# A change to a kernel

A Trainium2 kernel in raw Bass. Each change is traced through the code before it is run; then its result is given, and at the end why.

## The inputs

From the reference program:

~~~python
kernel_name = 'mk_decoder_postln_d1_seqx_r8_cc8c5e'
~~~

The reference program's inputs, by name, type and shape:

~~~text
x: float32 [32, 64, 256]
ctx_2048: float32 [32, 64, 256]
L0_attn_w_project: float32 [768, 256]
L0_attn_w_out: float32 [256, 256]
L0_xattn_Wq: float32 [64, 64]
L0_xattn_bq: float32 [64]
L0_xattn_Wk: float32 [64, 64]
L0_xattn_bk: float32 [64]
L0_xattn_Wv: float32 [64, 64]
L0_xattn_bv: float32 [64]
L0_xattn_Wo: float32 [64, 64]
L0_xattn_bo: float32 [64]
L0_ffn_w1: float32 [1024, 256]
L0_ffn_b1: float32 [1024]
L0_ffn_ln_g: float32 [1024]
L0_ffn_ln_b: float32 [1024]
L0_ffn_w2: float32 [256, 1024]
L0_ffn_b2: float32 [256]
~~~

## The kernel

This version passes the check below. Parts that the changes do not touch are left out, as marked.

~~~python
import itertools
from contextlib import ExitStack
import numpy as np
import concourse.bass as bass
from concourse import mybir
ALU = mybir.AluOpType
ACT = mybir.ActivationFunctionType
AXL = mybir.AxisListType
F32 = mybir.dt.float32
BF16 = mybir.dt.bfloat16
F16 = mybir.dt.float16
P = 128
D = 256
NPAIR = 16
SEQ = 64
SH, SD = 16, 16
XH, XC = 8, 8
INNER = 1024
# ... lines 19 to 46 left out
def build_layer(nc, x, xT, ctx, wpT, woT, xW, xB, rows, w1T, w2T, attn_tables, rotary_tables, out):
    with ExitStack() as outer:
        es = outer
        def sb(name, shape, dt=F32):
            return es.enter_context(nc.sbuf_tensor(name, shape, dt))
        def bank(name, dt=F32):
            return es.enter_context(nc.psum_tensor(name, [P, 2048 // (4 if dt == F32 else 2)], dt))
        def sem(name):
            return es.enter_context(nc.semaphore(name))
# ... lines 56 to 60 left out
        ident, mask = att_tab[:, 0:P], att_tab[:, P:P + SEQ]
# ... lines 62 to 75 left out
        gam, bet, b1r = (row_tab[:, D + INNER * k:D + INNER * (k + 1)] for k in range(3))
# ... lines 77 to 106 left out
        EARLY = 4
        HLO = sb("HLO", [P, EARLY, INNER])
# ... lines 109 to 112 left out
        f_ps, f_sb, xb2 = event("f_ps"), sem("f_sb"), event("xb2")
# ... lines 114 to 172 left out
        W_SUM, W_TOTAL, W_ROUND = 2, 6, 7
# ... lines 174 to 191 left out
        def u_transpose(pe, i, ps):
            wait(pe, u_sb, i, 1)
            for u in range(2):
                for b in range(2):
                    q = 2 * u + b
                    last = nc.tensor.transpose(ps[:, P * q:P * q + P], US[:, b, P * u:P * u + P], ident)
            last.then_inc(ut_ps.sem, 1)
        def att_transpose(pe, i, ps):
            wait(pe, u_nrm, i, 2)
            for u in range(2):
                last = nc.tensor.transpose(ps[:, P * u:P * u + P], AN[:, u].rearrange("p b c -> p (b c)"), ident)
# ... lines 203 to 282 left out
        def f_done(v):
            return 2 * (v + 1) if v < EARLY else EARLY + v + 1
# ... lines 285 to 315 left out
        def _(sp):
# ... lines 317 to 402 left out
            def body(i):
# ... lines 404 to 425 left out
                if W_TOTAL <= i.v < W_TOTAL + 4:
                    load_rows(i.v - W_TOTAL)
# ... lines 428 to 432 left out
        def _(pe):
# ... lines 434 to 468 left out
            def transpose_p(a):
                wait(pe, s_norm, a, 1)
                for g in range(2):
                    ps = use(g_b[2 - g], pt_sb, a, g + 1)
                    for j in range(4):
                        h = 2 * (4 * g + j)
                        last = nc.tensor.transpose(ps[:, P * j:P * j + P],
                                                   SP[:, h:h + 2, :].rearrange("p h s -> p (h s)"), ident)
# ... lines 477 to 531 left out
            def max_transpose(i, b, g):
                ps = use(g_b[g], mt_sb, i, 2 * b + 2)
                wait(pe, mx_red, i, 8 * b + 8)
                nc.tensor.matmul(ps[0:16, 0:P], MX[:, b].rearrange("p e h u -> p (e h u)"), ident,
# ... lines 536 to 560 left out
                                            VA[:, i.p, sc, b].rearrange("p h c -> p (h c)")[:, own:own + 32],
                                            PB[:, (2 * m + j % 2) % 4, j // 2, :],
                                            start=s4 == 0 and sc == 0, stop=s4 == 1 and sc == 1)
                last.then_inc(pv.sem, 1)
            def pv_step(v, m):
                late = int(v >= NPAIR - 2)
                return 16 * v + 2 * m + 2 + late
            def weight_total(g):
                use(g_b[g], Event(s_wq, 0), Pair(0, 0), 1)
                pe.wait_ge(s_wabs, 8)
                pe.wait_ge(s_late, NLATE)
                nc.tensor.matmul(g_b[g][:, 0:8], ones[:], wsum[:].rearrange("p k c -> p (k c)"), start=True, stop=True).then_inc(s_wtot, 1)
            def early_product(v):
                pe.wait_ge(s_tsb, batch_of(v) + 1)
                if v == 0:
                    wait(pe, mx_red, Pair(0, NPAIR - 1), 16)
                for c in range(2):
                    if v > 0:
                        pe.wait_ge(f_sb, f_done(v - 1) - 1 + c)
                    m = first_half(pe, v, c, mx_b[c][:, :])
                m.then_inc(f_ps.sem, 1)
            def idle_products(n):
                for _ in range(n):
                    nc.tensor.matmul(u_b[:, :], identb[:], maskb[:].rearrange("p h s -> p (h s)"), start=True, stop=True)
            pe.wait_ge(ld_wp, 16)
            def body(i):
                prev, nxt, j, a = i.plus(-1), i.plus(1), i.plus(2), i.plus(3)
                for s in range(16):
                    ahead, n = tile_at(i, s + AHEAD)
                    if real(ahead):
                        max_ready(ahead, n)
                        max_head(ahead, n, 0)
                    if real(i):
                        exp_ready(i, s)
                        exp_head(i, s, 0)
                    if real(ahead):
                        max_head(ahead, n, 1)
                    if real(i):
                        exp_head(i, s, 1)
                    if real(prev) and pv_step(prev.v, 7) == 16 * i.v + s:
                        pv_quad(prev, 7)
                    if s == 1 and fresh(a):
                        qk_proj(a, g_b[2])
                    if s == 2 and real(i):
                        max_transpose(i, 1, 0)
                    if s == (2 if i.v >= 0 else 5) and real(j):
                        rotary_proj("q", g_b[1], j)
                    if s == 3 and real(prev):
                        u_transpose(pe, prev, use(g_b[2], u_nrm, prev, 2))
                    if s == 4 and fresh(a):
                        scores(a)
                    if s == 5 and real(prev):
                        att_transpose(pe, prev, use(g_b[2], at_sb, prev, 1))
                    if s == 7 and real(nxt):
                        xv_proj(nxt)
                    if s == 9 and fresh(a):
                        rotary_proj("k", g_b[2], a)
                    if s == 9 and real(prev):
                        x_out_proj(pe, prev, use(g_b[1], ln2, prev, 1))
                    if s == 10 and real(nxt):
                        max_transpose(nxt, 0, 0)
                    if s == 12 and real(i.plus(4)):
                        v_proj(i.plus(4), g_b[0])
                    if s == (12 if i.v >= 0 else 8) and real(a):
# ... lines 625 to 631 stand in the diff
                    if i.v < 0:
                        idle_products({2: 1, 3: 1, 4: 1, 6: 2, 10: 1, 13: 1, 14: 1, 15: 1}.get(s, 0))
                    for n, (turn, step) in enumerate(T_STEPS):
                        if i.v == turn and s == step:
                            pe.wait_ge(s_tab, 4)
                            numbers_transpose(pe, n, use(g_b[2], Event(s_tsb, 0), Pair(0, 0), n + 1)[:, :].bitcast(F16))
                    if i.v == NPAIR - 1 and s in F_STEPS:
                        early_product(F_STEPS.index(s))
                    for m in range(7):
                        if real(i) and pv_step(i.v, m) == 16 * i.v + s:
                            pv_quad(i, m)
            def prologue():
                p0, p1, p2 = (Pair(0, n) for n in range(3))
                qk_proj(p0, g_b[2])
                pe.wait_ge(ld_wv, 16)
                v_proj(p0, mx_b[0])
                rotary_proj("k", e_b[0], p0)
                pe.wait_ge(s_tab, 3)
                scores(p0)
                qk_proj(p1, g_b[2])
                pe.wait_ge(s_init, NINIT)
                idle_products(12)
                transpose_p(p0)
                idle_products(2)
                self_pv(p0)
                idle_products(2)
                out_proj(p0)
                idle_products(2)
                scores(p1)
                v_proj(p1, mx_b[0])
                rotary_proj("q", mx_b[1], p0)
                rotary_proj("k", e_b[1], p1)
                qk_proj(p2, g_b[2])
                idle_products(5)
                transpose_p(p1)
                idle_products(2)
                self_pv(p1)
                idle_products(2)
                out_proj(p1)
                idle_products(2)
# ... lines 672 to 677 stand in the diff
        @block.scalar
        def _(act):
            def qk_copy(a, bank):
                wait(act, qk_ps, a, 1)
                if has(a, 1):
                    wait(act, sc_ps, a.plus(-1), 1)
                    for c in range(2):
                        wait(act, km[c], a.plus(-1), 1)
                nc.scalar.activation(QK[:].rearrange("p c t -> p (c t)"), bank[:, :], ACT.Copy).then_inc(qk_sb.sem, 1)
            def v_copy(a, bank):
                wait(act, vs_ps, a, 1)
                if has(a, 1):
                    act.wait_ge(crossed, 32 * a.v)
                    wait(act, ao_ps, a.plus(-1), 1)
                nc.scalar.activation(VS[:], bank[:, 0:D], ACT.Copy).then_inc(vs_sb.sem, 1)
                for b in range(2):
                    rows = slice(SEQ * b, SEQ * b + SEQ)
                    nc.scalar.activation(VM[rows, b].rearrange("p (j e f) -> p j e f", e=2, f=SD)[:, :, b],
                                         bank[rows, 0:D].rearrange("p (j e f) -> p j e f", e=2, f=SD)[:, :, b],
                                         ACT.Copy).then_inc(vs_sb.sem, 1)
            def self_exp(a, r):
                wait(act, sc_sub, a, 4 - r)
                part_r = SP[:].rearrange("p (c r k) s -> p c r (k s)", c=2, r=2)[:, :, r]
                nc.scalar.activation(part_r, part_r, ACT.Exp, scale=SD ** -0.5).then_inc(s_exp.sem, 1)
            def pt_copy(a):
                for g in range(2):
                    wait(act, pt_ps, a, g + 1)
                    if has(a, 1):
                        wait(act, ao_ps, a.plus(-1), 1)
                    nc.scalar.activation(PT[:, 4 * g:4 * g + 4, :].rearrange("p j t -> p (j t)"),
                                         g_b[2 - g][:, :], ACT.Copy).then_inc(pt_sb.sem, 1)
            def ao_copy(a):
                wait(act, ao_ps, a, 1)
                if has(a, 1):
                    wait(act, op_ps, a.plus(-1), 1)
                nc.scalar.activation(AO[:].rearrange("p c t -> p (c t)"), g_b[2][:, 0:D], ACT.Copy).then_inc(ao_sb.sem, 1)
            def mt_copy(i, b, g):
                wait(act, mt_ps, i, b + 1)
                before = i.plus(b - 1)
                if b == 1 or has(i, 1):
                    act.wait_ge(mrow[before.ring][1 - b], NMROW * (before.rounds + 1))
                nc.scalar.activation(MR[0:16, :], g_b[g][0:16, 0:P], ACT.Copy, scale=-1.0).then_inc(mt_sb.sem, 1)
            def exp_tile(i, n):
                wait(act, e_ps, i, n + 1)
                if has(i, 1) or n >= 4:
                    act.wait_ge(pv.sem, 8 * i.v + n // 2 - 1)
                nc.scalar.activation(PB[:, n % 4].rearrange("p e t -> p (e t)"), e_b[n % 2][:, :], ACT.Exp,
                                     scale=XC ** -0.5).then_inc(e_sb.sem, 1)
            def u_copy(i):
                wait(act, pv, i, 8)
                if has(i, 1):
                    wait(act, ut_ps, i.plus(-1), 1)
                nc.scalar.activation(US[:].rearrange("p s t -> p (s t)"), u_b[:, :], ACT.Copy).then_inc(u_sb.sem, 1)
            def norm1(a):
                wait(act, ln1, a, 6)
                nc.scalar.activation(XALL[:, a.v, :], Y1[:], ACT.Identity, bias=rs1[:, 2:3], scale=rs1[:, 1:2]).then_inc(ln1.sem, 1)
            def xv_copy(v):
                wait(act, xv_ps, v, 1)
                if has(v, 2):
                    wait(act, pv, v.plus(-2), 8)
                act.wait_ge(s_ones, 2)
                nc.scalar.activation(VA[:, v.p].rearrange("p s b h c -> p (s b) h c")[:, :, :, 0:XC],
                                     g_b[1][:, 0:D].rearrange("p (q h c) -> p q h c", q=4, h=XH),
                                     ACT.Copy).then_inc(xv_sb.sem, 1)
# ... lines 742 to 850 left out
        def _(dve):
# ... lines 852 to 898 left out
            def mt_low(i, b, g):
                wait(dve, mt_sb, i, 2 * b + 1)
                nc.vector.scalar_tensor_tensor(out=MR[32:48, :], in0=g_b[g][0:16, 0:P], scalar=-1.0, in1=MR[0:16, :],
                                               op0=ALU.mult, op1=ALU.subtract).then_inc(mt_sb.sem, 1)
            def weight_clip(n, step):
                w, q, k, c = WEIGHTS[n]
                cols = slice(512 * c, 512 * c + 512)
                if step == 0:
                    dve.wait_ge(s_wround, n + 1)
                    nc.vector.tensor_scalar(w[:, cols], w[:, cols], ROUND, 1.0, ALU.subtract, ALU.min).then_inc(s_wclip, 1)
                else:
                    dve.wait_ge(s_wclip, 4 * (n // 2) + n % 2 + 1)
                    nc.vector.tensor_scalar(q[:].rearrange("p k n -> p (k n)")[:, cols], w[:, cols],
                                            -1.0, None, ALU.max).then_inc(s_wclip, 1)
            def early_bias(v):
                wait(dve, f_ps, Pair(0, v), 1)
                dve.wait_ge(ld_rows, 16 * 4)
                for c in range(2):
                    cols = slice(512 * c, 512 * c + 512)
                    nc.vector.scalar_tensor_tensor(out=HLO[:, v, cols], in0=mx_b[c][:, :], scalar=deq1[:, v:v + 1],
                                                   in1=b1r[:, cols], op0=ALU.mult, op1=ALU.add).then_inc(f_sb, 1)
            def weight_scale():
                dve.wait_ge(s_wtot, 1)
                nc.vector.tensor_reduce(wtot[:], g_b[2][:, 0:8].rearrange("p (k c) -> p k c", k=2), AXL.X, ALU.add).then_inc(s_wq, 1)
                dve.wait_ge(s_wq, 1)
                nc.vector.tensor_scalar(wmean[:], wtot[:], 1.0 / (D * INNER), 1e-5, ALU.mult, ALU.max).then_inc(s_wq, 1)
                dve.wait_ge(s_wq, 2)
                nc.vector.reciprocal(winv[:], wmean[:]).then_inc(s_wq, 1)
            ones_rows(nc.vector, 1)
            dve.wait_ge(ld_att, 16)
            for r in range(2):
                own = slice(HALF * r, HALF * r + HALF)
                nc.vector.tensor_copy(identb[own, :].rearrange("p (b t) -> p b t", b=2),
                                      ident[own, own].unsqueeze(1).broadcast_to([HALF, 2, HALF])).then_inc(s_tab, 1)
            nc.vector.tensor_copy(maskb[:], mask.unsqueeze(1).broadcast_to([P, 8, SEQ])).then_inc(s_tab, 1)
            def body(i):
                prev, nxt, j, a = i.plus(-1), i.plus(1), i.plus(2), i.plus(3)
                for s in range(16):
                    ahead, n = tile_at(i, s + AHEAD)
                    if real(ahead):
                        max_tile(ahead, n)
                    if s == 2 and real(i):
                        mt_low(i, 1, 0)
                    if s == (2 if i.v >= 0 else 5) and real(j):
                        rotate("q", g_b[1], j)
                    if s == 3 and real(prev):
                        u_norm(dve, prev, 2)
                    if s == 4 and fresh(a):
                        row_max(a, 1)
                        row_max(a, 0)
                        minus_max(a, 1)
                    if s == 7 and fresh(a):
                        minus_max(a, 0)
                    if s == (9 if i.v >= 0 else 4) and real(a):
                        self_sum(a)
                    if s == 9 and real(a) and not fresh(a):
                        rotate("k", e_b[1], a)
                    if s == 10 and real(nxt):
                        mt_low(nxt, 0, 0)
                    if s == 10 and fresh(a):
                        rotate("k", g_b[2], a)
                    if s == 10 and real(prev):
                        norm2_stats(dve, prev, 1)
                    if s == 14 and real(prev):
# ... lines 963 to 969 stand in the diff
                    if s in (5, 6, 7, 8) and i.v in (NPAIR - 3, NPAIR - 1):
                        factor(dve, i.v // (NPAIR - 1), s - 5)
                    if i.v == NPAIR - 1 and s - 1 in F_STEPS:
                        early_bias(F_STEPS.index(s - 1))
                    if s == 1 and W_ROUND <= i.v - 1 < W_ROUND + 4:
                        for step in range(2):
                            for piece in range(2):
                                weight_clip(2 * (i.v - 1 - W_ROUND) + piece, step)
            def prologue():
                p0, p1, p2 = (Pair(0, n) for n in range(3))
                k_mask(dve, nc.vector, p0, 0, km)
                row_max(p0, 1)
                row_max(p0, 0)
                minus_max(p0, 1)
                minus_max(p0, 0)
                rotate("k", e_b[0], p0)
                self_sum(p0)
                self_norm(dve, nc.vector, p0)
                nc.vector.tensor_copy(identh[:], ident).then_inc(s_tab, 1)
                norm1_stats(p0)
                row_max(p1, 1)
                row_max(p1, 0)
                minus_max(p1, 1)
                minus_max(p1, 0)
                rotate("q", mx_b[1], p0)
                self_sum(p1)
                self_norm(dve, nc.vector, p1)
                rotate("k", e_b[1], p1)
                norm1_stats(p1)
                row_max(p2, 1)
                row_max(p2, 0)
                minus_max(p2, 1)
                minus_max(p2, 0)
            prologue()
            bodies(dve, body)
        @block.gpsimd
        def _(pool):
            for t, v in ((epsc, EPS), (half, -0.5)):
                nc.gpsimd.memset(t[:], v).then_inc(s_init, 1)
            nc.gpsimd.memset(VM[:], 0.0).then_inc(s_init, 1)
            for half_cols, v in ((0, 1.0), (1, 0.0)):
                nc.gpsimd.memset(VA[:].rearrange("p a s b h (z c) -> p (a s b h) z c", z=2)[:, :, half_cols], v).then_inc(s_ones, 1)
            for t, v in ((ones, 1.0), (halves, -0.5), (rnd, ROUND), (rnd16, ROUND16), (nrnd16, -OFF16)):
                nc.gpsimd.memset(t[:], v).then_inc(s_late, 1)
            pool.wait_ge(s_ones, 2)
            pool.wait_ge(s_late, NLATE)
            pool.wait_ge(s_init, NINIT)
            ones_rows(nc.gpsimd, 0)
            pool.wait_ge(s_pad[0], 2)
            pool.wait_ge(ld_att, 16)
            def prologue():
                p0, p1, p2 = (Pair(0, n) for n in range(3))
                k_mask(pool, nc.gpsimd, p0, 1, km)
                split_parts(pool, nc.gpsimd, "k", p0)
                for c in range(2):
                    k_mask(pool, nc.gpsimd, p1, c, km)
                rstd(pool, ln1, p0, mv1, rs1)
                split_parts(pool, nc.gpsimd, "q", p0)
                for c in range(2):
                    k_mask(pool, nc.gpsimd, p2, c, km)
                split_parts(pool, nc.gpsimd, "k", p1)
            def row_parts(steps):
                mid, low, own = slice(32, 64), slice(64, 96), slice(0, 96)
                for k in steps:
# ... lines 1034 to 1094 left out
        HHI = sb("HHI", [P, NPAIR - EARLY, INNER])
# ... lines 1096 to 1107 left out
        zs, zg, n_ps, ymax, sqr = event("zs"), event("zg"), event("n_ps"), event("ymax"), event("sqr")
        mom, DG = sb("mom", [P, 2, 6]), sb("DG", [P, 2, P])
        eps3, s_eps, s_rz = sb("eps3", [P, 3]), sem("s_eps"), sem("s_rz")
        s_base, s_root, fac = sem("s_base"), sem("s_root"), event("fac", 4)
        qd, q2_ps, q2_sb, z_ps = event("qd"), event("q2_ps"), event("q2_sb"), event("z_ps")
        zn, zshift, on = event("zn", 3), event("zshift"), event("on")
        st_o = [sem(f"st_o{p}") for p in range(2)]
        b1_banks = outer.enter_context(ExitStack())
        es = b1_banks
        t_b = [bank(f"t_b{n}", F16) for n in range(2)]
        f_b = [es.enter_context(nc.psum_tensor(f"f_b{n}", [P, INNER], F32)) for n in range(2)]
        b1_banks.close()
        es = outer
        tail_banks.close()
        n_b = [es.enter_context(nc.psum_tensor(f"n_b{n}", [P, INNER], F32)) for n in range(3)]
        r_b, z_b = bank("r_b", F16), bank("z_b")
        block = es.enter_context(nc.Block())
        last = Pair(0, NPAIR - 1)
        TURNS2 = NPAIR + 8
        def row_h(i):
            return HLO[:, i.v, :] if i.v < EARLY else HHI[:, i.v - EARLY, :]
        def pair_at(t, lag):
            return Pair(0, t - lag) if 0 <= t - lag < NPAIR else None
        LAG_G, LAG_N, LAG_Z = 1, 4, 6
        DRAIN = NPAIR + LAG_G
        LATE, AHEAD_G = NPAIR - 4, 4
        @block.scalar
        def _(act):
            def first_value(v):
                act.wait_ge(f_sb, f_done(v))
                i = Pair(0, v)
                nc.scalar.activation(row_h(i), row_h(i), ACT.Silu).then_inc(silu.sem, 1)
            def second_value(i):
                wait(act, silu, i, 1)
                nc.scalar.activation(row_h(i), row_h(i), ACT.Gelu).then_inc(gelu.sem, 1)
            def second_values(t):
                if i := pair_at(t, 4):
                    wait(act, ymax, i, 1)
                    if has(i, 1):
                        wait(act, sqr, i.plus(-1), 1)
                    nc.scalar.activation(SQ[:], n_b[i.ring][:, :], ACT.Square, scale=INNER ** -0.5,
                                         accum_out=mom[:, t % 2, 3:4]).then_inc(sqr.sem, 1)
                j = pair_at(t, 5)
                if j:
                    wait(act, fac, j, 3)
                    if has(j, 2):
                        wait(act, q2_ps, j.plus(-2), 1)
                    nc.scalar.activation(Q2[:, j.p, :], n_b[j.ring][:, :], ACT.Copy, bias=ROUND16,
                                         scale=sc[:, j.v, 6:7]).then_inc(qd.sem, 1)
                if (i := pair_at(t, 2)) and i.v != NPAIR - 1:
                    wait(act, shift, i, 1)
                    nc.scalar.activation(row_h(i)[:, SPLIT:], row_h(i)[:, SPLIT:], ACT.Identity, bias=nmh[:, i.p, 0:1],
                                         scale=root[:, (i.v + LAG_G) % 4, 0:1]).then_inc(zs.sem, 1)
                if (i := pair_at(t, 0)) and i.v >= AHEAD_G:
                    second_value(i)
                if j:
                    wait(act, q2_ps, j, 1)
                    if has(j, 2):
                        wait(act, z_ps, j.plus(-2), 1)
                    nc.scalar.activation(Q2T[:, j.p].rearrange("p k t -> p (k t)"), r_b[:, :],
                                         ACT.Copy, bias=-OFF16).then_inc(q2_sb.sem, 1)
            for v in range(LATE):
                first_value(v)
                if v == 0:
# ... lines 1172 to 1180 stand in the diff
            for t in range(TURNS2):
                second_values(t)
                if t == 2:
                    first_value(LATE)
                if t == 3:
                    for v in range(LATE + 1, NPAIR):
                        first_value(v)
        @block.gpsimd
        def _(pool):
            def power(t, cols, lags, done):
                if not any(pair_at(t, lag) for lag in lags):
                    pool.sem_inc(s_root, 1)
                    return
                if LAG_G in lags and (i := pair_at(t, LAG_G)):
                    wait(pool, hn, i, 3)
                if LAG_N in lags and (i := pair_at(t, LAG_N)):
                    wait(pool, sqr, i, 1)
                if LAG_Z in lags and (i := pair_at(t, LAG_Z)):
                    wait(pool, zn, i, 3)
                nc.gpsimd.tensor_tensor(base[:, t % 2, cols], mom[:, t % 2, 1::2][:, cols], eps3[:, cols], ALU.add).then_inc(s_eps, 1)
                powers.append(t)
                pool.wait_ge(s_eps, len(powers))
                nc.gpsimd.tensor_tensor(root[:, t % 4, cols], base[:, t % 2, cols], halves[:, cols], ALU.pow).then_inc(done, 1)
            def row_out(z):
                wait(pool, zshift, z, 1)
                if has(z, 2):
                    pool.wait_ge(st_o[z.p], 16 * z.uses)
                nc.gpsimd.tensor_scalar(O[:, z.p, :], Z[:, z.ring, :], root[:, (z.v + LAG_Z) % 4, 2:3], nmz[:, z.p, 0:1],
                                        ALU.mult, ALU.add).then_inc(on.sem, 1)
            def upper_product(i):
                wait(pool, zs, i, 1)
                nc.gpsimd.tensor_tensor(row_h(i)[:, SPLIT:], row_h(i)[:, SPLIT:], gam[:, SPLIT:], ALU.mult).then_inc(zg.sem, 1)
            def turn(t):
                z, i = pair_at(t, LAG_Z + 1), pair_at(t, 2)
                if z and t < DRAIN:
                    row_out(z)
                if i:
                    pool.wait_ge(s_root, t)
                    if has(i, 2):
                        wait(pool, n_ps, i.plus(-2), 1)
                    nc.gpsimd.tensor_scalar(DG[:, i.p, :], ident, root[:, (t - 1) % 4, 0:1], None, ALU.mult).then_inc(s_dg.sem, 1)
                if t >= DRAIN:
                    if pair_at(t, LAG_N):
                        power(t, slice(1, 2), (LAG_N,), s_root)
                    if z:
                        row_out(z)
                    if pair_at(t, LAG_Z):
                        power(t, slice(2, 3), (LAG_Z,), s_rz)
                else:
                    power(t, slice(0, 3), (LAG_G, LAG_N, LAG_Z), s_root)
                if i and i.v != NPAIR - 1:
                    upper_product(i)
            powers = []
            nc.gpsimd.memset(eps3[:], EPS).then_inc(s_base, 1)
            add_row(pool, 12)
            add_row(pool, 13)
            rstd(pool, ln2, last, mv2, rs2)
            wait(pool, ln2, last, 6)
            nc.gpsimd.tensor_scalar(XALL[:, last.v, :], Y2[:], rs2[:, 1:2], rs2[:, 2:3], ALU.mult, ALU.add).then_inc(ln2.sem, 1)
            mean_power(pool, 2)
            quantise(pool, 14)
            quantise(pool, 15)
            add_row(pool, 14)
            add_row(pool, 15)
            for t in range(TURNS2):
                turn(t)
        @block.tensor
        def _(pe):
            def first_product(v):
                i = Pair(0, v)
                pe.wait_ge(s_tsb, batch_of(v) + 1)
                if v - 2 >= EARLY:
                    pe.wait_ge(f_sb, f_done(v - 2))
                for c in range(2):
                    m = first_half(pe, v, c, f_b[i.p][:, 512 * c:512 * c + 512])
                m.then_inc(f_ps.sem, 1)
            def row_sum(i):
                if has(i, 3):
                    wait(pe, qd, i.plus(-3), 1)
                for c in range(2):
                    nc.tensor.matmul(n_b[i.ring][:, 512 * c:512 * c + 512], sel[:], BP[:, 512 * c:512 * c + 512],
                                     start=True, stop=False)
            def row_product(i):
                wait(pe, s_low, i, 1)
                wait(pe, s_dg, i, 1)
                if i.v != NPAIR - 1:
                    wait(pe, zg, i, 1)
                low = INNER if i.v == NPAIR - 1 else SPLIT
                for c in range(2):
                    for stat, cols in ((DG[:, i.p, :], slice(512 * c, min(512 * c + 512, low))),
                                       (ident, slice(max(512 * c, low), 512 * c + 512))):
                        if cols.start < cols.stop:
                            m = nc.tensor.matmul(n_b[i.ring][:, cols], stat, row_h(i)[:, cols], start=False,
                                                 stop=cols.stop == 512 * c + 512)
                m.then_inc(n_ps.sem, 1)
            def numbers(j):
                wait(pe, qd, j, 1)
                if has(j, 1):
                    wait(pe, q2_sb, j.plus(-1), 1)
                for k in range(8):
                    m = nc.tensor.transpose(r_b[:, P * k:P * k + P], low_half(Q2[:, j.p, P * k:P * k + P]), identh[:])
                m.then_inc(q2_ps.sem, 1)
            def second_product(j):
                wait(pe, q2_sb, j, 1)
                if has(j, 1):
                    wait(pe, zn, j.plus(-1), 1)
                for k in range(8):
                    m = nc.tensor.matmul(z_b[:, 0:D], Q2T[:, j.p, k, :], w2q[:, k, :], start=k == 0, stop=k == 7)
                m.then_inc(z_ps.sem, 1)
            u_transpose(pe, last, g_b[1])
            for v in range(EARLY, NPAIR):
                first_product(v)
                if v == EARLY:
                    numbers_transpose(pe, 3, t_b[0])
# ... lines 1295 to 1325 stand in the diff
            def first_bias(v):
                i = Pair(0, v)
                wait(dve, f_ps, i, 1)
                nc.vector.scalar_tensor_tensor(out=row_h(i), in0=f_b[i.p][:], scalar=deq1[:, v:v + 1],
                                               in1=b1r, op0=ALU.mult, op1=ALU.add).then_inc(f_sb, 1)
            def row_ceiling(f, prev):
                nc.vector.tensor_scalar(sc[:, f.v, 4:5], sc[:, f.v, 1:2], prev[:, 1:2], 1e-5,
                                        ALU.mult, ALU.max).then_inc(fac.sem, 1)
            def row_inverse(f):
                wait(dve, fac, f, 1)
                nc.vector.reciprocal(sc[:, f.v, 5:6], sc[:, f.v, 4:5]).then_inc(fac.sem, 1)
            def row_factors(f, prev):
                wait(dve, fac, f, 2)
                nc.vector.tensor_scalar(sc[:, f.v, 6:7], sc[:, f.v, 5:6], prev[:, 1:2], 127.0,
                                        ALU.mult, ALU.mult).then_inc(fac.sem, 1)
                nc.vector.tensor_scalar(sc[:, f.v, 7:8], sc[:, f.v, 4:5], wmean[:, 1:2], 1.0 / 127.0,
                                        ALU.mult, ALU.mult).then_inc(fac.sem, 1)
            def lower_columns(g, t):
                low = INNER if g.v == NPAIR - 1 else SPLIT
                nc.vector.scalar_tensor_tensor(out=row_h(g)[:, 0:low], in0=row_h(g)[:, 0:low], scalar=mom[:, (t - 1) % 2, 0:1],
                                               in1=gam[:, 0:low], op0=ALU.subtract, op1=ALU.mult).then_inc(s_low.sem, 1)
            def shift_h(g, t, prev):
                if has(g, 2):
                    wait(dve, zs, g.plus(-2), 1)
                nc.vector.tensor_scalar(nmh[:, g.p, 0:1], mom[:, (t - 1) % 2, 0:1], prev[:, 0:1], -1.0,
                                        ALU.mult, ALU.mult).then_inc(shift.sem, 1)
            def shift_z(o, t, prev):
                if has(o, 2):
                    wait(dve, on, o.plus(-2), 1)
                nc.vector.tensor_scalar(nmz[:, o.p, 0:1], mom[:, (t - 1) % 2, 4:5], prev[:, 2:3], -1.0,
                                        ALU.mult, ALU.mult).then_inc(zshift.sem, 1)
            def row_max_abs(j):
                wait(dve, n_ps, j, 1)
                nc.vector.tensor_reduce(sc[:, j.v, 1:2], n_b[j.ring][:, :], AXL.X, ALU.max,
                                        apply_absolute_value=True).then_inc(ymax.sem, 1)
            def z_sum(z):
                wait(dve, z_ps, z, 1)
                wait(dve, xb2, z, 1)
                if has(z, 3):
                    wait(dve, on, z.plus(-3), 1)
                nc.vector.scalar_tensor_tensor(out=Z[:, z.ring, :], in0=z_b[:, 0:D], scalar=sc[:, z.v, 7:8],
                                               in1=XALL[:, z.v, :], op0=ALU.mult, op1=ALU.add).then_inc(zn.sem, 1)
            def z_stats(z):
                wait(dve, zn, z, 1)
                nc.vector.bn_stats(stz[:, z.p, :], Z[:, z.ring, :]).then_inc(zn.sem, 1)
            def z_moments(z, t):
                wait(dve, zn, z, 2)
                nc.vector.bn_aggr(mom[:, t % 2, 4:6], stz[:, z.p, :]).then_inc(zn.sem, 1)
            def turn(t):
                i, j, z = pair_at(t, LAG_G), pair_at(t, 3), pair_at(t, LAG_Z)
                if t > LAG_G:
                    dve.wait_ge(s_root, t)
                f, g, o = pair_at(t, LAG_N + 1), pair_at(t, LAG_G + 1), pair_at(t, LAG_Z + 1)
                prev = root[:, (t - 1) % 4, :]
                if f:
                    row_ceiling(f, prev)
                if g and g.v != NPAIR - 1:
                    shift_h(g, t, prev)
                if f:
                    row_inverse(f)
                if o:
                    shift_z(o, t, prev)
                if f:
                    row_factors(f, prev)
                if i:
                    wait(dve, gelu, i, 1)
                    for c in range(2):
                        nc.vector.bn_stats(sth[:, i.p, 6 * c:6 * c + 6], row_h(i)[:, 512 * c:512 * c + 512]).then_inc(hn.sem, 1)
                if z:
                    z_sum(z)
                if i:
                    wait(dve, hn, i, 2)
                    nc.vector.bn_aggr(mom[:, t % 2, 0:2], sth[:, i.p, :]).then_inc(hn.sem, 1)
                if z:
                    z_stats(z)
                    z_moments(z, t)
                if g:
                    lower_columns(g, t)
                if j:
                    row_max_abs(j)
            def drain(t):
                j, z, prev = pair_at(t, 3), pair_at(t, LAG_Z), root[:, (t - 1) % 4, :]
                if f := pair_at(t, LAG_N + 1):
                    dve.wait_ge(s_root, t)
                    row_ceiling(f, prev)
                    row_inverse(f)
                    row_factors(f, prev)
                if g := pair_at(t, LAG_G + 1):
                    lower_columns(g, t)
                if o := pair_at(t, LAG_Z + 1):
                    if t > DRAIN:
                        dve.wait_ge(s_rz, t - DRAIN)
                    shift_z(o, t, prev)
                if j and j.v == NPAIR - 1:
                    row_max_abs(j)
                if z:
                    z_sum(z)
                    z_stats(z)
                    z_moments(z, t)
                if j and j.v != NPAIR - 1:
                    row_max_abs(j)
            nc.vector.memset(mom[:], 1.0).then_inc(s_base, 1)
            u_norm(dve, last, 1)
            for v in range(EARLY, NPAIR - 2):
                first_bias(v)
                if v == EARLY + 1:
# ... lines 1432 to 1442 stand in the diff
                (turn if t < DRAIN else drain)(t)
                if t in (1, 2):
                    first_bias(NPAIR - 3 + t)
        @block.sync
        def _(sp):
            for n in range(NPAIR):
                j = Pair(0, n)
                wait(sp, on, j, 1)
                sp.dma_start(out[j.v], O[:, j.p, :]).then_inc(st_o[j.p], 16)
            for p in range(2):
                sp.wait_ge(st_o[p], 16 * (NPAIR // 2))
def kernel(x, ctx_2048, L0_attn_w_project, L0_attn_w_out, L0_xattn_Wq, L0_xattn_bq, L0_xattn_Wk, L0_xattn_bk,
           L0_xattn_Wv, L0_xattn_bv, L0_xattn_Wo, L0_xattn_bo, L0_ffn_w1, L0_ffn_b1, L0_ffn_ln_g, L0_ffn_ln_b,
           L0_ffn_w2, L0_ffn_b2):
    import concourse.bacc as bacc
    from concourse.bass_utils import run_bass_kernel_spmd
    def flat(a):
        return np.ascontiguousarray(np.asarray(a))
    x = np.asarray(x)
    def by_parity(c):
        return c.reshape(HH, 2, XC).transpose(1, 2, 0).reshape(-1)
    chan = np.arange(XH * XC).reshape(XH, XC)
    plain = by_parity(chan)
    swap = by_parity(chan.reshape(XH, 2, XC // 2)[:, ::-1].reshape(XH, XC))
    inv_freq = (np.float32(1.0) / np.float32(10000.0) ** (np.arange(0, XC, 2, dtype=np.float32) / np.float32(XC)))
    angle = np.arange(D, dtype=np.float32)[:, None] * inv_freq[None, :].astype(np.float32)
    angle = np.concatenate([angle, angle], axis=-1).T
    sign = np.where(np.arange(XC) < XC // 2, -1.0, 1.0).astype(np.float32)[:, None]
    cos = np.tile(np.repeat(np.cos(angle), 2 * HH, axis=0), (2, 1))
    sin = np.tile(np.repeat(np.sin(angle) * sign, 2 * HH, axis=0), (2, 1))
    mask = np.where(np.arange(SEQ)[None, :] > (np.arange(P) % SEQ)[:, None], MASK, 0.0)
    kmask = (np.arange(P)[:, None] % HALF) // SD == np.arange(4)[None, :]
    weights = {"qA": np.asarray(L0_xattn_Wq)[plain], "qB": np.asarray(L0_xattn_Wq)[swap],
               "kA": np.asarray(L0_xattn_Wk)[plain], "kB": np.asarray(L0_xattn_Wk)[swap],
               "v": np.asarray(L0_xattn_Wv), "o": np.asarray(L0_xattn_Wo)}
    biases = {"qA": np.asarray(L0_xattn_bq)[plain], "qB": np.asarray(L0_xattn_bq)[swap],
              "kA": np.asarray(L0_xattn_bk)[plain], "kB": np.asarray(L0_xattn_bk)[swap],
              "v": np.asarray(L0_xattn_bv), "o": np.asarray(L0_xattn_bo)}
    split = np.arange(2 * XC * 2 * HH).reshape(2 * XC, 2, HH).transpose(1, 0, 2).reshape(2, 64)
    packed = np.arange(64).reshape(2, HH, XC).transpose(1, 0, 2).reshape(-1)
    cross_w, cross_b = np.zeros((P, len(XW), P), np.float32), np.zeros((P, len(XBIAS)), np.float32)
    for b in range(2):
        own = np.arange(64 * b, 64 * b + 64)
        for k, n in enumerate(XW):
            cross_w[64 * b:64 * b + 64, k, split[b] if n in ROTATED else own] = weights[n].T[packed] if n == "o" else weights[n].T
        for k, n in enumerate(XBIAS):
            cross_b[split[b] if n in ROTATED else own, k] = biases[n][packed] if n == "v" else biases[n]
    arrays = {
        "x": flat(x).reshape(NPAIR, P, D),
        "xT": flat(x.reshape(NPAIR, P, 2, P).transpose(0, 3, 2, 1)),
        "ctx": flat(ctx_2048).reshape(NPAIR, P, D),
        "wpT": flat(np.asarray(L0_attn_w_project).T), "woT": flat(np.asarray(L0_attn_w_out).T),
        "xW": cross_w, "xB": cross_b,
        "rows": flat(np.concatenate([np.asarray(v) for v in (L0_ffn_b2, L0_ffn_ln_g, L0_ffn_ln_b, L0_ffn_b1)])),
        "w1T": flat(np.asarray(L0_ffn_w1).T), "w2T": flat(np.asarray(L0_ffn_w2).T),
        "attn_tables": np.concatenate([np.eye(P), mask, kmask], axis=1).astype(np.float32),
        "rotary_tables": np.stack([cos, sin], axis=1).astype(np.float32),
    }
    nc = bacc.Bacc("TRN2", target_bir_lowering=False, num_devices=1)
    aps = {n: nc.dram_tensor("in_" + n, a.shape, mybir.dt.from_np(a.dtype), kind="ExternalInput").ap()
           for n, a in arrays.items()}
    aps["out"] = nc.dram_tensor("out_y", (NPAIR, P, D), F32, kind="ExternalOutput").ap()
    build_layer(nc, **aps)
    result = run_bass_kernel_spmd(nc, [{"in_" + n: a for n, a in arrays.items()}], core_ids=[0])
    return result.results[0]["out_y"].reshape(x.shape)
~~~

## The check

Each version is built for the chip and then run in the instruction-level simulator with its race detector on. The run must end, and the outputs must be finite and agree with the reference within bounds. A version can fail by a data race, a semaphore race, a deadlock, NaN or inf, wrong values, a read of memory that it has not written, or a refusal by the build. The simulator fills memory that was never written with NaN and refuses most reads of bytes that still belong to an earlier tile.

## Change 1, to the kernel above

~~~diff
--- before.py
+++ after.py
@@ -625,7 +625,7 @@
                         transpose_p(a)
                     if s == (13 if i.v >= 0 else 9) and real(a):
                         self_pv(a)
-                    if s == 13 and i.v == W_TOTAL:
+                    if s == 14 and i.v == W_TOTAL:
                         weight_total(2)
                     if s == (15 if i.v >= 0 else 11) and real(a):
                         out_proj(a)
@@ -672,6 +672,7 @@
                 scores(p2)
                 v_proj(p2, e_b[0])
                 rotary_proj("k", e_b[1], p2)
+                idle_products(5)
             prologue()
             bodies(pe, body)
             pv_quad(Pair(0, NPAIR - 1), 7)
@@ -963,7 +964,7 @@
                         norm2_max(dve, prev)
                     if s == 15 and real(a):
                         norm1_stats(a)
-                    if s == 14 and i.v == W_TOTAL:
+                    if s == 15 and i.v == W_TOTAL:
                         weight_scale()
                     if s == 1 and i.v in (NPAIR - 3, NPAIR - 1):
                         mean_square(dve, i.v // (NPAIR - 1))
@@ -1172,9 +1173,9 @@
                     at_copy(act, last, 0)
                 if v == 1:
                     numbers_copy(act, 3, t_b[0])
-                if v == 3:
+                if v == EARLY + 1:
                     square_sum(act, last)
-                if v == 9:
+                if v == LATE - 1:
                     numbers_copy(act, 4, t_b[1])
             for v in range(AHEAD_G):
                 second_value(Pair(0, v))
@@ -1295,31 +1296,33 @@
                     att_transpose(pe, last, g_b[0])
                 if v == EARLY + 1:
                     x_out_proj(pe, last, g_b[1])
-                if v == EARLY + 6:
+                if v == NPAIR - 3:
                     numbers_transpose(pe, 4, t_b[1])
-            def idle_sums(n, r):
+            def idle_sums(n, b):
                 for _ in range(n):
-                    nc.tensor.matmul(n_b[r][:, 0:512], ident, gam[:, 0:512], start=True, stop=True)
+                    nc.tensor.matmul(b[:, 0:512], ident, gam[:, 0:512], start=True, stop=True)
             pe.wait_ge(s_bp, NBP)
             for t in range(TURNS2):
                 i = pair_at(t, 3)
                 if i and i.v == 0:
-                    idle_sums(7, 0)
-                if i and i.v in (1, 2):
-                    pe.wait_ge(f_sb, f_done(NPAIR - 3 + i.v))
+                    idle_sums(7, n_b[0])
+                if i and i.v == 1:
+                    pe.wait_ge(f_sb, f_done(NPAIR - 1))
                 if i:
                     row_sum(i)
                 if t >= NPAIR + 4:
-                    idle_sums(1, 1)
+                    idle_sums(1, n_b[1])
                 if i and i.v == NPAIR - 1:
                     row_product(i)
+                if t in (4, 5):
+                    idle_sums(2 * t - 7, z_b)
                 if j := pair_at(t, 6):
                     second_product(j)
                 if i and i.v != NPAIR - 1:
                     row_product(i)
                 if j := pair_at(t, 5):
                     if t >= NPAIR + 3:
-                        idle_sums(1, 1)
+                        idle_sums(1, n_b[1])
                     numbers(j)
         @block.vector
         def _(dve):
@@ -1432,11 +1435,12 @@
                     norm2_stats(dve, last, 1)
                 if v == EARLY + 3:
                     norm2_max(dve, last)
+                if v == EARLY + 4:
                     mean_square(dve, 2)
-                if v == EARLY + 4:
+                if v == EARLY + 5:
                     factor(dve, 2, 0)
                     factor(dve, 2, 1)
-                if v == EARLY + 5:
+                if v == EARLY + 6:
                     factor(dve, 2, 2)
                     factor(dve, 2, 3)
             for t in range(TURNS2):
~~~

### Trace

1. Hunks in the diff's order.
 - PE body: `weight_total(2)` moves from s == 13 to s == 14 of turn `W_TOTAL` = 6. It touches `g_b[2]`, `s_wtot` and the `use` record (`s_wq`, 1).
 - PE prologue: `idle_products(5)` is added at the end and writes `u_b`.
 - DVE body: `weight_scale()` moves from s == 14 to s == 15. It touches `g_b[2]`, `wtot`, `s_wq`.
 - ACT tail: `square_sum(act, last)` moves from v 3 to 5. `numbers_copy(act, 4, t_b[1])` moves from v 9 to 11 (LATE = 12).
 - PE tail: `numbers_transpose(pe, 4, t_b[1])` moves from v 10 to 13. `idle_sums` takes a bank. The `f_sb` waits at i.v 1 and 2 become one wait at i.v 1. Idle matmuls into `z_b` are added at t 4 and 5.
 - DVE tail: `mean_square(dve, 2)` moves from v 7 to 8, and the factors from 8 and 9 to 9 and 10.

2. Does moving `weight_total` disturb `g_b[2]`? In turn 6, a.v = 9. PE order is `transpose_p` (s 12), `self_pv` (s 13), then `weight_total` (s 14), then `out_proj` (s 15). In the earlier order `weight_total` also followed `self_pv`, since it stood below it in the body. Its bank claim goes through `use(g_b[2], Event(s_wq, 0), Pair(0, 0), 1)`, so the next claimant is to wait for `s_wq` 1. `T_STEPS` is left out, but its claims go through the same `use(g_b[2], ...)`. No unguarded access appears.

3. Can the DVE move close a cycle? At s 15 the DVE now runs `norm1_stats(a)` first and `weight_scale()` after it, because the latter stands lower in the body. `norm1_stats(9)` needs the result of `out_proj(9)`, which PE issues after `weight_total`. If `out_proj` claims `g_b[2]`, PE waits for `s_wq` 1, which the DVE gives only after `norm1_stats`: a deadlock. The body of `out_proj` is left out, so its bank has to be inferred.

4. Evidence on that bank. PE's prologue reads `transpose_p(p0)`, idle, `self_pv(p0)`, idle, `out_proj(p0)`, idle, `scores(p1)`. Each idle group stands before a wait on a consumer. `scores(p1)` needs `qk_copy(p1)`, whose product `qk_proj(p1, g_b[2])` was issued long before. The idle before `scores(p1)` therefore suggests that scores reuse the bank of `out_proj`. Scores cover 16 heads of 64 columns, 1024 fp32, so two 2 KiB banks. In the body they run at s 4, between `u_transpose` (s 3, `g_b[2]`) and `att_transpose` (s 5, `g_b[2]`), and their rows are still read at s 4 to 7. They fit `g_b[0]` and `g_b[1]`. So `out_proj` is most likely in one of those, and PE reaches it without `s_wq`. The suspicion is improbable but not closed by a printed line.

5. PE's `qk_proj(a, g_b[2])` at s 1 of turn 7 can wait on `s_wq`, and the DVE reaches `weight_scale` at the end of turn 6. `weight_clip` first runs at turn 8 (`W_ROUND <= i.v - 1`). No cycle there.

6. `idle_products(5)`: reads `identb` and `maskb`, writes `u_b`. PE has passed `pe.wait_ge(s_tab, 3)` before, and the same call runs earlier in the prologue. The first reader of `u_b` is `u_copy(Pair 0)`, after `wait(act, pv, i, 8)`, and the body issues idle products itself while i.v < 0. The matmuls carry start and stop, so they leave no open group. Closed.

7. ACT tail, `square_sum` at v 5: ACT first needs `f_sb` ≥ f_done(5) = 10. It presumably needs `XALL[:, 15]`, written by Pool after `rstd(pool, ln2, last, ...)`, which needs `norm2_stats(dve, last, 1)`. The guard of that line is `v == EARLY + 1`, so it precedes `v == EARLY + 3`. DVE runs `mean_square` after first_bias(8), so it waits on an ACT instruction that depends on first_bias(5) and that statistic. PE's first products up to product 10 wait on `f_sb` counts that DVE gives before `mean_square` and on an `s_tsb` that ACT gives by v 1, not on `silu`, so ACT's wait does not block them. Pool's `mean_power(pool, 2)`, DVE's factors at 9 and 10, then Pool's `quantise` 14 and 15 follow in chain order. Closed.

8. Can number batch 4 deadlock? ACT at v 11 waits for the transposes issued by PE after `first_product(13)`. That product needs f_done(11) = 16, from first_bias(11), and `s_tsb` ≥ batch_of(13) + 1. `batch_of` is left out. Pool's tail quantises exactly 14 and 15 for the last factor group, and batch 3 is transposed at v == EARLY, so rows 12 and 13 fit batch 3 and rows 14 and 15 batch 4. Then product 13 needs `s_tsb` 4, given by `numbers_copy(act, 3, ...)` at ACT v 1. Product 14 is the first to need 5, issued after the transposes. Pool's quantise needs DVE factors at v 10, and first_bias(10) needs only product 10. No cycle.

9. After that, DVE leaves its loop at v 13 and turn(1) waits `gelu` of row 0, which ACT issues after `numbers_copy` 4. Its needs are all met above. first_bias(14) and (15) follow turns 1 and 2, giving `f_sb` = 8 + 12 = 20.

10. The merged wait: at t = 4 PE waits f_done(15) = 20. This is stronger and earlier than 19 at t 4 and 20 at t 5. first_bias(15) runs after DVE turn(2), where `pair_at(2, 3)` is None, so turn 2 needs no `n_ps`. Product 15 is already issued by PE. turn(3) needs PE's t 3, before this wait. No cycle.

11. New idle matmuls into `z_b`: counts 2·4 − 7 = 1 and 2·5 − 7 = 3. `z_b` is F32 [P, 512], one bank; `ident` and `gam` are fp32 in SBUF, legal operands. `z_b` reuses PSUM of an earlier tensor: some bank of `g_b`, `t_b` or `f_b`. If `f_b`, `f_sb` 20 shows the last `first_bias` read done. If `t_b`, PE's wait on `s_tsb` 5 in product 14 covers `numbers_copy` 4. If a tail bank, its DVE reads precede first_bias(15), and ACT's `at_copy` precedes `numbers_copy` 4; the Trainium skill describes the ScalarE and VectorE queues as strict FIFO. All are behind waits passed at t 4.

12. Does the idle output disturb results? The first real use is `second_product` at t 6, start on k == 0. The PSUM page of the Trainium skill says such a matmul clears the bank's bits and overwrites. `z_sum` reads only after `z_ps`. At t 4 and 5 the open row-sum group is in `n_b[1]` and `n_b[2]`, other banks. Closed.

13. Other `idle_sums` calls pass `n_b[0]` and `n_b[1]`, the same banks as before. At t 3 `n_b[0]` is behind the same waits: product 14 still waits for `s_tsb` 5 although the copy moved later.

14. Weighing: the riskiest new data access is the `z_b` idle at t 4, closed by `pe.wait_ge(f_sb, f_done(NPAIR - 1))`. The remaining risk is the DVE order of step 3, judged unlikely from step 4. Forecast: the version passes.

Verdict before the run: it passes the check (chance of passing: 82 in 100).

### Result

The version passed the check.

## Why change 1 passed

A near version failed with a data race:

~~~text
PsumBankConflict: PSUM bank conflict (core 0): PE WRITE(z_b) and the earlier DVE READ(f_b1) both use PSUM bank 7, partitions 0-31, and nothing orders them: the earlier instruction is DVE instruction #667 and engine PE is only synchronized with DVE instructions through #666.
[cut]
~~~

From that version to this one:

~~~diff
--- before.py
+++ after.py
@@ -1307,6 +1307,6 @@
                 if i and i.v == 0:
                     idle_sums(7, n_b[0])
-                if i and i.v in (1, 2):
-                    pe.wait_ge(f_sb, f_done(NPAIR - 3 + i.v))
+                if i and i.v == 1:
+                    pe.wait_ge(f_sb, f_done(NPAIR - 1))
                 if i:
                     row_sum(i)
~~~

The change's most fragile access is the idle matmul into `z_b` at t == 4. `z_b` shares PSUM bank 7 with `f_b1`, which holds the product of row 15 that DVE's `first_bias(15)` reads.

The kernel keeps this right with `pe.wait_ge(f_sb, f_done(NPAIR - 1))`, placed ahead of `idle_sums(2 * t - 7, z_b)` at i.v == 1, which is t == 4. `f_done(15)` is 4 + 15 + 1 = 20. The four early rows give 8 increments and rows 4 to 15 give 12, so 20 is reached only once `first_bias(15)` has finished.

The near version waited for `f_done(NPAIR - 3 + i.v)`: 19 at t == 4, reached after `first_bias(14)`, and 20 only at t == 5. Its message reports `WRITE(z_b)` against `READ(f_b1)`, with PE synchronized only through #666. Likely #667 is `first_bias(15)` and #666 is `lower_columns` of row 0 at the end of `turn(2)`, which PE's `wait(pe, s_low, i, 1)` at t == 3 covers.

The rule, from the message and the PSUM page of the Trainium skill, is that two engines on one bank and quadrant must be ordered.

On a chip. No chip run of this version is shown, and a pass in the simulator leaves that open.

The trace in hindsight. The forecast was right, by the right cause. Steps 10 and 11 decided it: the wait for 20 stands at t == 4, ahead of the idle write. 

The near version's message settles step 11's doubt about which tensor `z_b` replaces: bank 7 was shared with `f_b1`, the case in which `f_b` is covered by `f_sb` 20. The pass settles the possible cycle in steps 3 and 4, where the bank of `out_proj` was inferred from left-out lines.

Steps 7, 8, 11 and 13 also leaned on unprinted lines, for `square_sum`, `batch_of` and the `s_tsb` count of 5; the pass shows no fault there, but no run shows those values.

To carry over. When filler matmuls are moved to a PSUM tensor that reuses freed banks, find the last reader of the old tensor on each bank and check that the semaphore value waited for before the first filler includes that read, not the one before it.
